# Gated delta-rule attention with low-rank expert feed-forward blocks in fp32

A Trainium2 kernel in raw Bass, and a series of changes to it. Each change is traced through the code, then its result is given.

The kernel handles 16 heads in NG = 4 groups of G = 4, and walks each group's sequence in NCH = 8 chunks of C = 64 tokens for two batches. For every group TensorE projects q, k, v and the decay into PSUM banks, ScalarE, VectorE and GpSimd turn them into convolved and decayed operands, and `run_slots` then overlaps the step of one chunk with the scan of the chunk before it. Within a chunk TensorE forms products over six levels and inverts the triangular pair matrix by doubling, with ScalarE and VectorE moving each partial result from PSUM to SBUF. Buffers such as `kq`, `ks`, `tt` and `aq` have two slots chosen by chunk parity. Every hand-over between engines is a semaphore count such as `kb_ready`, `n_ready`, `tm_ready` or `tt_ready`, and the four `*_free` semaphores form a barrier between groups.

## The inputs

The reference program's inputs, by name, type and shape:

~~~text
L0_attn_hidden_states: float32 [2, 512, 256]
L0_attn_Wq: float32 [256, 2048]
L0_attn_Wk: float32 [256, 2048]
L0_attn_Wv: float32 [256, 2048]
L0_attn_conv_q: float32 [4, 1, 2048]
L0_attn_conv_k: float32 [4, 1, 2048]
L0_attn_conv_v: float32 [4, 1, 2048]
L0_attn_Wb: float32 [256, 16]
L0_attn_Wfa: float32 [256, 128]
L0_attn_Wfb: float32 [128, 2048]
L0_attn_Wga: float32 [256, 128]
L0_attn_Wgb: float32 [128, 2048]
L0_attn_A_log: float32 [1, 1, 16, 1]
L0_attn_dt_bias: float32 [2048]
L0_attn_rms_scale: float32 [128]
L0_attn_Wo: float32 [2048, 256]
L0_ffn_W_base: float32 [256, 256]
L0_ffn_b_base: float32 [256]
L0_ffn_A_s: float32 [256, 16]
L0_ffn_B_s: float32 [16, 256]
L0_ffn_A_r: float32 [6, 256, 16]
L0_ffn_B_r: float32 [6, 16, 256]
L0_ffn_W_router: float32 [256, 6]
L0_ffn_b_router: float32 [6]
~~~

## The kernel

This version passes the check below. Parts that the changes do not touch are left out, as marked.

~~~python
from contextlib import ExitStack
import numpy as np
import concourse.bass as bass
from concourse import mybir
ALU = mybir.AluOpType
ACT = mybir.ActivationFunctionType
F32 = mybir.dt.float32
U8 = mybir.dt.uint8
AX = mybir.AxisListType
ds = bass.ds
P = 128
B, S, HID = 2, 512, 256
H, D = 16, 128
TAPS = 4
E, R, TOP = 6, 16, 2
T = B * S
C = 64
NCH = S // C
KT = HID // P
G = 4
NG = H // G
UN = G * P
HU = UN // 2
LEVELS = [1 << l for l in range(C.bit_length() - 1)]
NL = len(LEVELS)
LN_EXP = "natural_log_exp_and_others"
SILU_TANH = "silu_and_others"
EPS_L2, EPS_RMS, EPS_LN = 1e-6, 1e-5, 1e-5
SCALE = float(D) ** -0.5
SOFT_MAX = 40.0
RW = (1 + E) * R
NROW = RW + 1
DT = 3 * TAPS
ITEMS = G * B
HALF = NCH // 2
GATE_BANKS = (5, 7)
UC = G * C
HC = UC // 2
TT0, NMAT0, AQ0 = 0, 1, NL + 1
def build(nc, a, out):
    ctx = ExitStack()
    with ctx:
        def sb(name, shape):
            return ctx.enter_context(nc.sbuf_tensor(name, shape, F32))
        def sems(names):
            return [ctx.enter_context(nc.semaphore(x)) for x in names.split()]
        psum = ctx.enter_context(nc.psum_tensor("psum", [P, 8, 512], F32))
# ... lines 48 to 51 left out
        masks = ctx.enter_context(nc.sbuf_tensor("masks", [P, NL, HU], U8))
        eps = sb("eps", [P, 2])
        region = sb("region", [P, 10 * UN])
        def part(k, n=1):
            return region[:, k * UN:(k + n) * UN]
# ... lines 57 to 63 left out
        PADW = TAPS - 1 + S
# ... lines 65 to 93 left out
        sm = sb("sm", [P, 3, NCH])
        faT = sb("faT", [P, T])
        gaT = sb("gaT", [P, NCH, B, C])
        beta16 = sb("beta16", [H, T])
        btok = sb("btok", [P, NCH, H])
        gw = sb("gw", [P, 3, KT, G * D])
        gfb = sb("gfb", [P, G * D])
        ggb = sb("ggb", [P, G * D])
        gwo = sb("gwo", [P, G, HID])
        gsel = sb("gsel", [H, G])
        qkv = sb("qkv", [P, 3, G, B, S])
        flat_q = qkv[:, 0].rearrange("p g b s -> p (g b s)")
        wfa, wga = (flat_q[:, i * KT * D:(i + 1) * KT * D].rearrange("p (k r) -> p k r", k=KT) for i in range(2))
        wbeta = flat_q[:, 2 * KT * D:2 * KT * D + KT * H].rearrange("p (k r) -> p k r", k=KT)
        fmasks = qkv[:, 1].rearrange("p g b s -> p (g b s)")[:, 0:NL * C].rearrange("p (l n) -> p l n", l=NL)
        dec = sb("dec", [P, G, B, S])
        kq = sb("kq", [P, 2, 2, UN])
        vtap = [kq[:, 0, 0], kq[:, 0, 1], kq[:, 1, 0]]
        ks = sb("ks", [P, 2, UN])
        kraw = sb("kraw", [P, 2, UN])
        tots = [es] + [sb(f"tot{h}", [P, UN // h])[:, :] for h in LEVELS[1:]]
        gamma = sb("gamma", [P, 2, UN // C])
        pairs = sb("pairs", [P, NL + 3, UC])
        tt = pairs[:, TT0:TT0 + 2]
        nmat = pairs[:, NMAT0:NMAT0 + NL]
        aq = pairs[:, AQ0:AQ0 + 2]
        fmat = sb("fmat", [P, NL - 1, UC])
        state = sb("state", [P, B, UN])
        ssq = sb("ssq", [P, 3, G])
        mhalf = sb("mhalf", [P, G])
        eps_sum = sb("eps_sum", [P, G])
        in_x, in_small, in_ffn, in_low, in_group, in_wo, stored = sems("in_x in_small in_ffn in_low in_group in_wo stored")
        const_ready, ident_ready, pool_chain, dve_chain, act_chain = sems("const_ready ident_ready pool_chain dve_chain act_chain")
        rows_done, chan_ready, nega_ready = sems("rows_done chan_ready nega_ready")
        ln_centred, ln_rstd, ln_ready, ln_tr, hT_act, hT_dve = sems("ln_centred ln_rstd ln_ready ln_tr hT_act hT_dve")
        f_low, f_sub, f_exp, f_hw, f_hwT, f_hwTs, f_out, x_ready = sems("f_low f_sub f_exp f_hw f_hwT f_hwTs f_out x_ready")
        low_done, low_copied, beta_done, beta_exp, beta_ready, beta_turned, beta_copied = sems("low_done low_copied beta_done beta_exp beta_ready beta_turned beta_copied")
        pe_free, dve_free, act_free, pool_free = sems("pe_free dve_free act_free pool_free")
        gprep, wos_ready, state_zero = sems("gprep wos_ready state_zero")
        q_done, k_done, v_done, f_done, b_done, n_done = sems("q_done k_done v_done f_done b_done n_done")
        sq_ready, z_ready, z_exp, z_ln, sp_ready, dec_ready = sems(
            "sq_ready z_ready z_exp z_ln sp_ready dec_ready")
        n_ln, r_ready, normed, conv_chain, conved, v_taps, v_chain, gate_done, gated = sems(
            "n_ln r_ready normed conv_chain conved v_taps v_chain gate_done gated")
        kb_ready, es_ready, kraw_ready, qraw_ready, vs_ready, kq_ready = sems(
            "kb_ready es_ready kraw_ready qraw_ready vs_ready kq_ready")
        diag_done, diag_ready, level_done, updated, n_ready = sems("diag_done diag_ready level_done updated n_ready")
        t0_done, ti_ready = sems("t0_done ti_ready")
        y_done, f_ready, tm_done, tm_ready, tt_done, tt_ready = sems("y_done f_ready tm_done tm_ready tt_done tt_ready")
        vt_done, kst_done, kst_ready = sems("vt_done kst_done kst_ready")
        r_done, rs_ready, u_done, us_ready, o_done = sems("r_done rs_ready u_done us_ready o_done")
        sdec_ready, s_done, state_ready = sems("sdec_ready s_done state_ready")
        osq_ready, ssq_ready, rms_chain, rms_ready, og_ready, on_ready = sems(
            "osq_ready ssq_ready rms_chain rms_ready og_ready on_ready")
        ot_done, ot_ready, wo_done, x_added = sems("ot_done ot_ready wo_done x_added")
        block = ctx.enter_context(nc.Block())
        def by_batch(ap):
            return [ap[b].rearrange("(c i) d -> i c d", i=C) for b in range(B)]
        def chunk(buf, c):
            return buf[:, :, :, ds(c * C, C)]
        def gbi(ap):
            return ap.rearrange("p (g b i) -> p g b i", g=G, b=B)
        def gd(ap):
            return ap.rearrange("p (g d) -> p g d", g=G)
        def half(ap, h, upper):
            if len(ap.shape) == 3:
                return ap.rearrange("p a (n t) -> p a n t", t=2 * h)[:, :, :, upper * h:upper * h + h]
            return ap.rearrange("p (n t) -> p n t", t=2 * h)[:, :, upper * h:upper * h + h]
        def blocks(ap, h):
            return ap.rearrange("p (n t) -> p n t", t=h)
        def unit(ap, u):
            return ap[:, u * P:(u + 1) * P]
        def rows(b):
            return slice(b * C, (b + 1) * C)
        def cell(ap, b, u):
            return ap[b * C:(b + 1) * C, u * C:(u + 1) * C]
        def tokens(b, u):
            return slice(u * P + b * C, u * P + (b + 1) * C)
        def pair(first, second):
            return pairs[:, first:second + 1:second - first]
        def spread(ap, n):
            return ap.rearrange("p (m o) -> p m o", o=1).broadcast_to((ap.shape[0], ap.shape[1], n))
        N_FFN = 8 + KT - 1
        N_SMALL = 6
        N_LOW = 3
        N_GROUP = 5
        @block.sync
        def _(eng):
# ... lines 182 to 194 left out
            TH = TAPS * H
            for dst, src in (
# ... lines 197 to 200 left out
                    (rows2[TH + H:TH + H + 1, :], a["rms_scale"].rearrange("(a d) -> a d", a=1)),
                    (negA[:, :], a["A_log"].rearrange("a b h c -> (a b c) h").broadcast_to((P, H)))):
                eng.dma_start(dst, src).then_inc(in_small, 16)
            for dst, src in ((wfa, a["Wfa"]), (wga, a["Wga"]), (wbeta, a["Wb"])):
                eng.dma_start(dst, src.rearrange("(k p) r -> p k r", p=P)).then_inc(in_low, 16)
            def group_weights(g):
                cols = ds(g * (G * D), G * D)
                for i, w in enumerate(("Wq", "Wk", "Wv")):
                    eng.dma_start(gw[:, i], a[w].rearrange("(k p) r -> p k r", p=P)[:, :, cols]).then_inc(in_group, 16)
                eng.dma_start(gfb[:, :], a["Wfb"][:, cols]).then_inc(in_group, 16)
                eng.dma_start(ggb[:, :], a["Wgb"][:, cols]).then_inc(in_group, 16)
            def output_weights(g):
                eng.dma_start(gwo[:, :, :],
                              a["Wo"].rearrange("(h p) n -> p h n", p=P)[:, ds(g * G, G), :]).then_inc(in_wo, 16)
            group_weights(0)
            output_weights(0)
            with eng.Fori(1, NG) as g:
                eng.wait_ge(gate_done, NCH * g)
                group_weights(g)
                eng.wait_ge(pe_free, g + 1)
                output_weights(g)
            eng.wait_ge(x_ready, 2)
            for b in range(B):
                eng.dma_start(by_batch(out)[b], x[b * C:(b + 1) * C, :, :]).then_inc(stored, 16)
            eng.wait_ge(stored, 16 * B)
        def move_hT(f, kt, i):
            src = bank[2 * kt + i]
            if f == 1:
                return (hT[:, kt].rearrange("p (b c i) -> p c b i", b=B, c=NCH)[:, i * HALF:(i + 1) * HALF],
                        src[:, :].rearrange("p (c b i) -> p c b i", b=B, c=HALF))
            return hT[:, kt, i * 512:(i + 1) * 512], src[:, :]
        def run_slots(eng, slot, g):
            n0 = g * NCH
            slot(g, n0, 0, 0, scan=False)
            with eng.Fori(0, NCH // 2 - 1) as w:
                slot(g, n0 + 2 * w + 1, 2 * w + 1, 1)
                slot(g, n0 + 2 * w + 2, 2 * w + 2, 0)
            slot(g, n0 + NCH - 1, NCH - 1, 1, following=False)
            slot(g, n0 + NCH, NCH, 0, step=False, following=False)
        def barrier(eng, own, g):
            for s in (pe_free, dve_free, act_free, pool_free):
                if s is not own:
                    eng.wait_ge(s, g + 1)
        @block.gpsimd
        def _(eng):
# ... lines 246 to 249 left out
            eng.memset(eps_sum[:, :], EPS_RMS * D / (SCALE * SCALE))
            eng.memset(ident[:, :], 0.0).then_inc(pool_chain, 1)
            eng.wait_ge(pool_chain, 1)
            eng.affine_select(out=ident[:, :], in_=ident[:, :], compare_op=ALU.not_equal, fill=1.0,
# ... lines 254 to 257 left out
            for b in range(B):
                eng.tensor_copy(
                    id64[rows(b), :].rearrange("p (u i) -> p u i", u=G),
                    ident[rows(b), rows(b)].rearrange("p (o i) -> p o i", o=1).broadcast_to((C, G, C))).then_inc(pool_chain, 1)
                eng.wait_ge(pool_chain, 3 + b)
            def level_mask(l, base, step, mult):
                h = LEVELS[l]
                v = fmasks[:, l, :].rearrange("p (n t) -> p n t", t=h)
                return eng.affine_select(out=v, in_=v, compare_op=ALU.is_ge, fill=0.0, base=base,
                                         pattern=[[step, P // (2 * h)], [0, h]], channel_multiplier=mult)
# ... lines 268 to 286 left out
            eng.drain().then_inc(pool_free, 1)
            def slot(g, n, c, p, step=True, scan=True, following=True):
                if scan:
                    eng.wait_ge(ssq_ready, n)
                    eng.tensor_tensor(ssq[:, 1], ssq[:, 0], eps_sum[:, :], ALU.add).then_inc(rms_chain, 1)
                    eng.wait_ge(rms_chain, n)
                    eng.tensor_tensor(ssq[:, 2], ssq[:, 1], mhalf[:, :], ALU.pow).then_inc(rms_ready, 1)
# ... lines 294 to 308 left out
        def _(eng):
            chain = [0]
            def link(ins):
                chain[0] += 1
                ins.then_inc(act_chain, 1)
                eng.wait_ge(act_chain, chain[0])
            def layer_norm(f):
                for k in range(2):
                    i = slice(k * HALF, (k + 1) * HALF)
                    eng.wait_ge(ln_centred, 2 * f + k + 1)
                    for c in range(k * HALF, (k + 1) * HALF):
                        last = eng.activation(junk[:, c], hn[:, c], ACT.Square, accum_out=st[:, 2, c:c + 1])
                    link(last)
                    link(eng.activation(st[:, 3, i], st[:, 2, i], ACT.Ln, bias=eps[:, 1:2], scale=1.0 / HID))
                    eng.activation(st[:, 4, i], st[:, 3, i], ACT.Exp, scale=-0.5).then_inc(ln_rstd, 1)
                for i in range(2):
                    eng.wait_ge(ln_tr, 4 * f + 2 * i + 1)
                    eng.activation(*move_hT(f, 0, i), ACT.Copy).then_inc(hT_act, 1)
            def feed_forward(j):
                eng.wait_ge(f_sub, j + 1)
                eng.activation(gt[:, :, :], lg[:, :, :], ACT.Exp).then_inc(f_exp, 1)
                for i in range(2):
                    eng.wait_ge(f_hwT, 2 * j + i + 1)
                    eng.activation(hwT[:, i * HALF:(i + 1) * HALF, :].rearrange("p c t -> p (c t)"),
                                   bank[6 + i][0:NROW, :], ACT.Copy).then_inc(f_hwTs, 1)
# ... lines 334 to 336 left out
            link(eng.activation(negA[:, :], negA[:, :], ACT.Exp))
            eng.activation(negA[:, :], negA[:, :], ACT.Copy, scale=-1.0).then_inc(nega_ready, 1)
            layer_norm(0)
            feed_forward(0)
# ... lines 341 to 351 left out
            for i in range(2):
                eng.wait_ge(beta_turned, i + 1)
                eng.activation(beta16[:, i * HALF * P:(i + 1) * HALF * P], bank[i][0:H, :], ACT.Copy,
                               scale=-1.0).then_inc(beta_copied, 1)
            eng.drain().then_inc(act_free, 1)
            def item(g, hh, b):
                j = hh * B + b
                i = g * ITEMS + j
                eng.wait_ge(q_done, i + 1)
                if j:
                    eng.wait_ge(n_done, 2 * i)
                eng.activation(sq[:, 0], bank[0][:, :], ACT.Square).then_inc(sq_ready, 1)
                eng.wait_ge(k_done, i + 1)
                eng.activation(sq[:, 1], bank[1][:, :], ACT.Square).then_inc(sq_ready, 1)
                for t in range(2):
                    eng.wait_ge(n_done, 2 * i + t + 1)
                    if j:
                        eng.wait_ge(normed, 2 * i - 1 + t)
# ... lines 370 to 372 left out
                if j:
                    decays(i - 1, *divmod(j - 1, B))
                eng.wait_ge(v_done, i + 1)
                if j:
                    eng.wait_ge(v_chain, (TAPS - 1) * i)
# ... lines 378 to 387 left out
            def decays(i, hh, b):
                eng.wait_ge(sp_ready, i + 1)
                eng.activation(dec[:, hh, b], sp, ACT.Exp, scale=gnegA[:, hh:hh + 1]).then_inc(dec_ready, 1)
            def head(n, c):
                eng.activation(gbi(kraw[:, 0]), chunk(qkv[:, 1], c), ACT.Silu).then_inc(kraw_ready, 1)
                eng.activation(gbi(kraw[:, 1]), chunk(qkv[:, 0], c), ACT.Silu).then_inc(qraw_ready, 1)
                eng.activation(gbi(es), chunk(dec, c), ACT.Copy).then_inc(es_ready, 1)
            def fill_tt(p):
                eng.activation(tt[:, p], id64[:, :], ACT.Copy).then_inc(ti_ready, 1)
            def slot(g, n, c, p, step=True, scan=True, following=True):
                m, q = n - 1, 1 - p
                def inverse(l):
                    h = LEVELS[l]
                    if l < NL - 1:
                        eng.wait_ge(tm_done, (NL - 2) * n + l)
                        eng.activation(half(tmat, h, 0), blocks(bank[3][:, 0:HC], h), ACT.Copy).then_inc(tm_ready, 1)
                    eng.wait_ge(tt_done, (NL - 1) * n + l)
                    eng.activation(half(tt[:, p], h, 1), blocks(bank[2][:, 0:HC], h), ACT.Copy).then_inc(
                        tt_ready, 2 if l == 1 else 1)
                def gates(*chunks):
                    if not scan:
                        for gc in chunks:
                            eng.wait_ge(gate_done, NCH * g + gc + 1)
                            eng.activation(gate[:, gc], bank[GATE_BANKS[gc % 2]][:, :], ACT.Tanh, scale=0.5).then_inc(gated, 1)
                def decay_state(b):
                    for u in range(G):
                        last = eng.activation(unit(sdec[:, b], u), unit(state[:, b], u), ACT.Copy,
                                              scale=gamma[:, q, u * B + b:u * B + b + 1])
                    last.then_inc(sdec_ready, 1)
                if scan:
                    eng.wait_ge(state_ready, B * m + g + 1)
                    eng.wait_ge(updated, NL * n)
                    decay_state(0)
                    eng.wait_ge(r_done, n)
                    eng.activation(rs, bank[4][:, :], ACT.Copy).then_inc(rs_ready, 1)
                if step:
                    eng.wait_ge(t0_done, n + 1)
                    eng.activation(tmat, bank[3][:, UC:2 * UC], ACT.Copy).then_inc(tm_ready, 2)
                if scan:
                    decay_state(1)
# ... lines 428 to 469 left out
            with eng.Fori(0, NG) as g:
                n0 = g * NCH
                barrier(eng, act_free, g)
                eng.wait_ge(gprep, g + 1)
                for hh in range(G):
                    for b in range(B):
# ... lines 476 to 489 left out
        def _(eng):
            def layer_norm(f):
                for i in range(2):
                    eng.wait_ge(ln_ready, 2 * f + i + 1)
                    for kt in range(KT):
                        for c in range(HALF):
                            last = eng.transpose(bank[2 * kt + i][:, c * P:(c + 1) * P],
                                                 hn[:, i * HALF + c, kt * P:(kt + 1) * P], ident[:, :])
                        last.then_inc(ln_tr, 1)
                eng.wait_ge(hT_act, 2 * f + 2)
                eng.wait_ge(hT_dve, 2 * f + 2)
# ... lines 501 to 531 left out
            eng.transpose(bank[4][:, 0:P], rows1[:, :], ident[:, :])
            eng.transpose(bank[5][:, 0:nrow2], rows2[0:nrow2, :], ident[0:nrow2, 0:nrow2]).then_inc(rows_done, 1)
            layer_norm(0)
            eng.wait_ge(chan_ready, 1)
# ... lines 536 to 553 left out
            for c in range(NCH):
                last = eng.transpose(bank[c // HALF][0:H, (c % HALF) * P:(c % HALF + 1) * P], btok[:, c, :], ident[:, :])
                if c % HALF == HALF - 1:
                    last.then_inc(beta_turned, 1)
            eng.wait_ge(beta_copied, 2)
            eng.wait_ge(const_ready, 1)
            eng.drain().then_inc(pe_free, 1)
            def project(g, hh, b):
                j = hh * B + b
                i = g * ITEMS + j
                cols = slice(hh * D, (hh + 1) * D)
                toks = slice(b * S, (b + 1) * S)
                def columns(t, freed, value, done):
                    if j:
                        eng.wait_ge(freed, value)
                    for kt in range(KT):
                        last = eng.matmul(bank[t][:, :], gw[:, t, kt, cols], hT[:, kt, toks],
                                          start=(kt == 0), stop=(kt == KT - 1))
                    last.then_inc(done, 1)
                columns(0, normed, 2 * i - 1, q_done)
                columns(1, normed, 2 * i, k_done)
                for t in range(2):
                    eng.wait_ge(sq_ready, 2 * i + t + 1)
                    if j:
                        eng.wait_ge(n_ln, 2 * i - 1 + t)
                    eng.matmul(bank[5 + t][:, :], ones[:, :], sq[:, t], start=True, stop=True).then_inc(n_done, 1)
                columns(2, v_taps, i, v_done)
                if j:
                    eng.wait_ge(sp_ready, i)
                eng.matmul(bank[3][:, :], gfb[:, cols], faT[:, toks], start=True, stop=True).then_inc(f_done, 1)
            def level_products(n, p, l):
                h = LEVELS[l]
                if l == 0:
                    eng.wait_ge(kq_ready, n + 1)
                    eng.wait_ge(kb_ready, n + 1)
                else:
                    eng.wait_ge(updated, NL * n + l)
                o = bank[l % 2][:, 0:UC].rearrange("p (a u n t) -> p a u n t", a=2, u=G, t=h)
                for u in range(G):
                    for b in range(B):
                        last = eng.matmul(o[rows(b), :, u], ks[:, p, tokens(b, u)],
                                          half(kq[:, p, :, tokens(b, u)], h, 1), start=True, stop=True)
                last.then_inc(level_done, 1)
            def head_beta(c):
                for u in range(G):
                    last = eng.matmul(unit(bank[6], u), gsel[:, u:u + 1].broadcast_to((H, P)),
                                      beta16[:, ds(c * P, P)],
                                      start=True, stop=True)
                last.then_inc(b_done, 1)
            def head_diagonal(n, p):
                eng.wait_ge(kb_ready, n + 1)
                eng.wait_ge(qraw_ready, n + 1)
                for u in range(G):
                    for b in range(B):
                        last = eng.matmul(cell(bank[1][:, UC:2 * UC], b, u), ks[:, p, tokens(b, u)],
                                          kraw[:, 1, tokens(b, u)], start=True, stop=True)
                last.then_inc(diag_done, 1)
            def slot(g, n, c, p, step=True, scan=True, following=True):
                m, q = n - 1, 1 - p
                def level(l):
                    level_products(n, p, l)
                def invert_pairs():
                    eng.wait_ge(const_ready, 1)
                    eng.wait_ge(n_ready, NL * n + 1)
                    for u in range(G):
                        for b in range(B):
                            last = eng.matmul(cell(bank[3][:, UC:2 * UC], b, u), cell(tt[:, p], b, u), id64[rows(b), 0:C],
                                              start=True, stop=True)
                    last.then_inc(t0_done, 1)
                def inverse_y(l):
                    h = LEVELS[l]
                    eng.wait_ge(const_ready, 1)
                    eng.wait_ge(n_ready, NL * n + l + 1)
                    eng.wait_ge(tm_ready, NL * n + l + 1)
                    o = bank[3][:, HC:UC].rearrange("p (u n t) -> p u n t", u=G, t=h)
                    for u in range(G):
                        for b in range(B):
                            last = eng.matmul(o[rows(b), u], cell(nmat[:, l], b, u), half(cell(tmat, b, u), h, 0),
                                              start=True, stop=True)
                    last.then_inc(y_done, 1)
                def inverse_t(l):
                    h = LEVELS[l]
                    eng.wait_ge(const_ready, 1)
                    eng.wait_ge(f_ready, NL * n + l + 1)
                    if l > 1:
                        eng.wait_ge(tt_ready, NL * n + l)
                    if l < NL - 1:
                        o = bank[3][:, 0:HC].rearrange("p (u n t) -> p u n t", u=G, t=h)
                        for u in range(G):
                            for b in range(B):
                                last = eng.matmul(o[rows(b), u], cell(tt[:, p], b, u), half(cell(fmat[:, l - 1], b, u), h, 0),
                                                  start=True, stop=True)
                        last.then_inc(tm_done, 1)
                    o = bank[2][:, 0:HC].rearrange("p (u n t) -> p u n t", u=G, t=h)
                    for u in range(G):
                        for b in range(B):
                            last = eng.matmul(o[rows(b), u], cell(fmat[:, l - 1], b, u), half(cell(tt[:, p], b, u), h, 1),
                                              start=True, stop=True)
                    last.then_inc(tt_done, 1)
                def gates(*chunks):
                    if not scan:
                        for gc in chunks:
                            if gc >= 2:
                                eng.wait_ge(gated, NCH * g + gc - 1)
                            eng.matmul(bank[GATE_BANKS[gc % 2]][:, :], gaT[:, gc].rearrange("p b i -> p (b i)"), ggb[:, :],
                                       start=True, stop=True).then_inc(gate_done, 1)
                if scan:
                    eng.wait_ge(state_ready, B * m + g + 1)
                    eng.wait_ge(updated, NL * n)
                    for u in range(G):
                        for b in range(B):
                            last = eng.matmul(unit(bank[4], u)[rows(b), :], kq[:, q, 0, tokens(b, u)], unit(state[:, b], u),
                                              start=False, stop=True, skip_group_check=True)
                    last.then_inc(r_done, 1)
# ... lines 668 to 727 left out
                gates(6)
                if scan:
                    eng.wait_ge(on_ready, n)
                    eng.wait_ge(state_ready, B * n + g + 1)
                    for u in range(G):
                        last = eng.transpose(unit(bank[7], u), unit(og, u), ident[:, :])
                    last.then_inc(ot_done, 1)
                if step:
                    inverse_y(4)
                gates(7)
                if following:
                    if scan:
                        eng.wait_ge(state_ready, B * n + g + 1)
                    head_beta(c + 1)
                if step:
                    inverse_t(4)
                    eng.wait_ge(updated, NL * n + NL)
                    if scan:
                        eng.wait_ge(ot_ready, n)
                    else:
                        eng.wait_ge(gated, NCH * g + NCH)
                    for u in range(G):
                        last = eng.transpose(unit(bank[7], u), unit(ks[:, p], u), ident[:, :])
                    last.then_inc(kst_done, 1)
                if following:
                    head_diagonal(n + 1, q)
                if step:
                    inverse_y(5)
                if scan:
                    eng.wait_ge(ot_ready, n)
                    for u in range(G):
                        last = eng.matmul(bank[5][:, 0:HID], unit(oT, u), gwo[:, u, :], start=(u == 0), stop=(u == G - 1))
                    last.then_inc(wo_done, 1)
                if step:
                    inverse_t(5)
                if following:
                    level_products(n + 1, q, 0)
                if step and scan:
                    eng.wait_ge(x_added, n)
            with eng.Fori(0, NG) as g:
                barrier(eng, pe_free, g)
                eng.wait_ge(in_group, 16 * N_GROUP * g + 16 * N_GROUP)
                eng.wait_ge(gprep, g + 1)
                for hh in range(G):
                    for b in range(B):
                        project(g, hh, b)
                last_item = ITEMS * g + ITEMS
                eng.wait_ge(n_ln, 2 * last_item)
                head_beta(0)
                eng.wait_ge(normed, 2 * last_item)
                eng.wait_ge(v_taps, last_item)
                eng.wait_ge(sp_ready, last_item)
                head_diagonal(g * NCH, 0)
                level_products(g * NCH, 0, 0)
                eng.wait_ge(wos_ready, g + 1)
                run_slots(eng, slot, g)
                eng.drain().then_inc(pe_free, 1)
            layer_norm(2)
            feed_forward(1)
        @block.vector
        def _(eng):
            chain = [0]
            def link(ins):
                chain[0] += 1
                ins.then_inc(dve_chain, 1)
                eng.wait_ge(dve_chain, chain[0])
            def layer_norm(f):
                tiles = [slice(i * HALF, (i + 1) * HALF) for i in range(2)]
                for i in tiles:
                    link(eng.tensor_reduce(st[:, 0, i], x[:, i, :], AX.X, ALU.add))
                    link(eng.tensor_scalar(st[:, 1, i], st[:, 0, i], 1.0 / HID, None, ALU.mult))
                    eng.tensor_tensor(hn[:, i], x[:, i, :], spread(st[:, 1, i], HID), ALU.subtract).then_inc(ln_centred, 1)
                for k, i in enumerate(tiles):
                    eng.wait_ge(ln_rstd, 2 * f + k + 1)
                    eng.tensor_tensor(hn[:, i], hn[:, i], spread(st[:, 4, i], HID), ALU.mult).then_inc(ln_ready, 1)
                for i in range(2):
                    eng.wait_ge(ln_tr, 4 * f + 2 * i + 2)
                    eng.tensor_copy(*move_hT(f, 1, i)).then_inc(hT_dve, 1)
# ... lines 806 to 859 left out
            eng.wait_ge(beta_ready, 1)
            eng.drain().then_inc(dve_free, 1)
            def item(g, hh, b):
                j = hh * B + b
# ... lines 864 to 866 left out
                def conv(tap):
                    for t in range(2):
                        o = qkv[:, t, hh, b, :]
                        src = pad[:, t, tap:tap + S]
                        w = gchan[:, t * TAPS + tap, hh:hh + 1]
                        if tap == 0:
                            last = eng.tensor_scalar(o, src, w, None, ALU.mult)
                        else:
                            eng.wait_ge(conv_chain, chained * i + 2 * (tap - 1) + t + 1)
                            last = eng.scalar_tensor_tensor(out=o, in0=src, scalar=w, in1=o, op0=ALU.mult, op1=ALU.add)
                        last.then_inc(conv_chain if tap < TAPS - 1 else conved, 1)
                for t in range(2):
                    if j:
                        eng.wait_ge(conved, 2 * i - 1 + t)
                    eng.wait_ge(r_ready, 2 * i + t + 1)
                    eng.tensor_tensor(pad[:, t, TAPS - 1:], bank[t][:, :], rr[:, t], ALU.mult).then_inc(normed, 1)
                eng.wait_ge(normed, 2 * i + 2)
                conv(0)
                eng.wait_ge(f_done, i + 1)
                if j:
                    eng.wait_ge(z_ln, i)
# ... lines 888 to 894 left out
            def decays(n, p, l):
# ... lines 896 to 900 left out
                else:
                    eng.wait_ge(diag_ready, n + 1)
                    eng.wait_ge(ti_ready, n + 1)
                eng.wait_ge(level_done, NL * n + l + 1)
                eng.tensor_tensor(half(kq[:, p], h, 1), half(kq[:, p], h, 1),
                                  lower.rearrange("p (a n o) -> p a n o", a=1, o=1).broadcast_to((P, 2, nb, h)), ALU.mult)
                eng.tensor_tensor(half(ks[:, p], h, 0), half(ks[:, p], h, 0), spread(upper, h), ALU.mult)
                eng.tensor_tensor(tots[l + 1] if l < NL - 1 else gamma[:, p], lower, upper, ALU.mult).then_inc(updated, 1)
            def keep_pairs(n, p, l):
                h = LEVELS[l]
                if l == 0:
                    o = pair(TT0 + p, AQ0 + p)
                else:
                    o = pair(NMAT0 + l, AQ0 + p)
                mask = masks[:, l].rearrange("p (a n t) -> p a n t", a=2, t=h)
                eng.copy_predicated(half(o, h, 1), mask,
                                    bank[l % 2][:, 0:UC].rearrange("p (a n t) -> p a n t", a=2, t=h)).then_inc(n_ready, 1)
            def head(n, p):
                eng.wait_ge(kraw_ready, n + 1)
                eng.wait_ge(qraw_ready, n + 1)
                eng.wait_ge(es_ready, n + 1)
                eng.tensor_tensor(kq[:, p], kraw[:, :, :], es.rearrange("p (o i) -> p o i", o=1).broadcast_to((P, 2, UN)),
                                  ALU.mult).then_inc(kq_ready, 1)
                eng.wait_ge(b_done, n + 1)
                eng.tensor_tensor(ks[:, p], kraw[:, 0], bank[6][:, :], ALU.mult).then_inc(kb_ready, 1)
                eng.wait_ge(diag_done, n + 1)
                eng.tensor_tensor(aq[:, p], id64[:, :], bank[1][:, UC:2 * UC], ALU.mult).then_inc(diag_ready, 1)
            def slot(g, n, c, p, step=True, scan=True, following=True):
                m, q = n - 1, 1 - p
                def level(l):
                    decays(n, p, l)
                def keep(l):
                    keep_pairs(n, p, l)
                def inverse(l):
                    h = LEVELS[l]
                    eng.wait_ge(y_done, (NL - 1) * n + l)
                    lower = [half(v, h, 0) for v in (fmat[:, l - 1], id64[:, :])]
                    eng.tensor_tensor(lower[0], lower[1], blocks(bank[3][:, HC:UC], h), ALU.add).then_inc(
                        f_ready, 2 if l == 1 else 1)
                if step:
                    level(1)
                    keep(1)
                    level(2)
                    keep(2)
                    inverse(1)
                    level(3)
                    keep(3)
                    inverse(2)
                if scan:
                    eng.wait_ge(sdec_ready, B * n)
                    eng.wait_ge(s_done, n)
                    for b in range(B):
                        eng.tensor_tensor(state[:, b], sdec[:, b], bank[6 + b][:, :], ALU.add).then_inc(state_ready, 1)
                    eng.wait_ge(osq_ready, n)
                    eng.tensor_reduce(ssq[:, 0], gd(osq), AX.X, ALU.add).then_inc(ssq_ready, 1)
                    eng.scalar_tensor_tensor(out=og, in0=gate[:, ds(c - 1, 1), :].rearrange("p a d -> p (a d)"),
                                             scalar=1.0, in1=bank[5][:, :], op0=ALU.add, op1=ALU.mult).then_inc(og_ready, 1)
                if step:
                    level(4)
                    keep(4)
                    inverse(3)
                    level(5)
                    keep(5)
                    inverse(4)
                if following:
                    head(n + 1, q)
                if step:
                    inverse(5)
                if scan:
                    eng.wait_ge(wo_done, n)
                    v = x[:, ds(c - 1, 1), :].rearrange("p a d -> p (a d)")
                    eng.tensor_tensor(v, v, bank[5][:, 0:HID], ALU.add).then_inc(x_added, 1)
                if following:
                    decays(n + 1, q, 0)
                    keep_pairs(n + 1, q, 0)
            with eng.Fori(0, NG) as g:
                barrier(eng, dve_free, g)
                heads = ds(g * G, G)
                eng.memset(pad[:, :, 0:TAPS - 1], 0.0)
                eng.tensor_copy(gchan[:, :, :], chan[:, :, heads])
                eng.tensor_copy(gnegA[:, :], negA[:, heads])
                eng.tensor_copy(gsel[:, :], ident[0:H, heads]).then_inc(gprep, 1)
                eng.memset(state[:, :, :], 0.0).then_inc(state_ready, 1)
                eng.wait_ge(gprep, g + 1)
                for hh in range(G):
                    for b in range(B):
                        item(g, hh, b)
                eng.wait_ge(in_wo, 16 * g + 16)
                eng.tensor_scalar(gwo[:, :, :], gwo[:, :, :], rmsc[:, :], -0.5 * float(D) ** 0.5, ALU.mult, ALU.mult).then_inc(wos_ready, 1)
                head(g * NCH, 0)
                decays(g * NCH, 0, 0)
                keep_pairs(g * NCH, 0, 0)
                run_slots(eng, slot, g)
                eng.drain().then_inc(dve_free, 1)
            layer_norm(2)
            feed_forward(1)
_PRE = {"L0_attn_hidden_states": "x"}
_INS = ["L0_attn_hidden_states", "L0_attn_Wq", "L0_attn_Wk", "L0_attn_Wv", "L0_attn_conv_q", "L0_attn_conv_k",
# ... lines 999 to 1001 left out
def kernel(**inputs):
# ... lines 1003 to 1008 left out
    for name in _INS:
# ... lines 1010 to 1012 left out
        aps[short] = nc.dram_tensor(f"in_{name}", v.shape, _mybir.dt.from_np(v.dtype), kind="ExternalInput").ap()
    out = nc.dram_tensor("out", (B, S, HID), F32, kind="ExternalOutput").ap()
# ... lines 1015 to 1018 left out
~~~

## The check

Each version is built for the chip and then run in the instruction-level simulator with its race detector on. The run must end, and the outputs must be finite and agree with the reference within bounds. A version can fail by a data race (a PSUM bank conflict among them), a semaphore race, a deadlock, NaN or inf, wrong values, a read of memory that it has not written, or a refusal by the build. The simulator fills memory that was never written with NaN and refuses most reads of bytes that still belong to an earlier tile.

## Change 1, to the kernel above

~~~diff
--- before.py
+++ after.py
@@ -773,7 +773,6 @@
                         project(g, hh, b)
                 last_item = ITEMS * g + ITEMS
                 eng.wait_ge(n_ln, 2 * last_item)
-                head_beta(0)
                 eng.wait_ge(normed, 2 * last_item)
                 eng.wait_ge(v_taps, last_item)
                 eng.wait_ge(sp_ready, last_item)
~~~

The change removes the `head_beta(0)` call that TensorE makes before the first chunk of each group. Two things are to be checked: whether `b_done` still reaches the `n + 1` for which `head` waits on every chunk, and whether `bank[6]` holds the current group's chunk-0 beta when `head(g * NCH, 0)` multiplies it into `ks`.

`head` waits for `b_done` at `n + 1` on every chunk. `run_slots` calls `slot` with `following` true for c = 0 to 6, so `head_beta(c + 1)` adds seven increments per group, for chunks 1 to 7. NCH is 8, and the increment for chunk 0 came from the removed call. In group 0, VectorE's `head(g * NCH, 0)` needs `b_done` at 1, and the first `head_beta` call left stands inside `slot`.

TensorE has to get to that slot. It first calls `head_diagonal(g * NCH, 0)`, which opens with `eng.wait_ge(kb_ready, n + 1)`, here 1. The increment of `kb_ready` hangs on the multiplication into `ks[:, p]`, and that stands behind the `b_done` wait in VectorE's `head`. TensorE holds with `kb_ready` at 0, VectorE holds with `b_done` at 0, and each needs the other to move.

At the second place, `project` wrote `bank[5 + t]`, which is `bank[6]` at t = 1, with a sum of squares instead of beta. That second fault is never reached, because the multiplication cannot start.

Verdict: it deadlocks.

Result: the version deadlocked.

~~~text
DeadlockException: Deadlock detected!
simulate(): machine quiescent with 9 timeline(s) still parked — deadlock:
  Core 0: PE waits for DVE, DVE waits for PE.
  The program has branches, so an instruction said to be still to come may never run.
  Core 0: PE is stuck at I-1579 (EventSemaphore, just before kernel.py:608): kb_ready (Sem164) is 0 and must be >= 1. DVE I-3522 (TensorTensor, kernel.py:924) would add 1, but DVE is stuck at it; 3 more instructions would add to it.
  Core 0: DVE is stuck at I-3522 (TensorTensor, kernel.py:924): b_done (Sem147) is 0 and must be >= 1. PE I-1792 (Matmult, kernel.py:599) would add 1, but comes 178 instructions after I-1579, where PE is stuck; 2 more instructions would add to it.
[cut]
~~~

## Change 2, to the kernel above

~~~diff
--- before.py
+++ after.py
@@ -617,7 +617,7 @@
                     eng.wait_ge(n_ready, NL * n + 1)
                     for u in range(G):
                         for b in range(B):
-                            last = eng.matmul(cell(bank[3][:, UC:2 * UC], b, u), cell(tt[:, p], b, u), id64[rows(b), 0:C],
+                            last = eng.matmul(cell(bank[2][:, 0:UC], b, u), cell(tt[:, p], b, u), id64[rows(b), 0:C],
                                               start=True, stop=True)
                     last.then_inc(t0_done, 1)
                 def inverse_y(l):
@@ -625,7 +625,7 @@
                     eng.wait_ge(const_ready, 1)
                     eng.wait_ge(n_ready, NL * n + l + 1)
                     eng.wait_ge(tm_ready, NL * n + l + 1)
-                    o = bank[3][:, HC:UC].rearrange("p (u n t) -> p u n t", u=G, t=h)
+                    o = bank[2][:, UC:UC + HC].rearrange("p (u n t) -> p u n t", u=G, t=h)
                     for u in range(G):
                         for b in range(B):
                             last = eng.matmul(o[rows(b), u], cell(nmat[:, l], b, u), half(cell(tmat, b, u), h, 0),
~~~

The change moves the output of `invert_pairs` to `bank[2][:, 0:UC]` and that of `inverse_y` to `bank[2][:, UC:UC + HC]`. Two things are to be checked: whether the ScalarE copy into `tmat` after `t0_done` reads the columns `invert_pairs` writes, and whether VectorE's `inverse` reads after `y_done` the columns `inverse_y` writes.

`invert_pairs` now fills columns 0 to 255 of `bank[2]`, while the copy after `t0_done` still reads `bank[3][:, UC:2 * UC]`. `inverse_y` fills columns 256 to 383 of `bank[2]`, while VectorE's `inverse` still reads `bank[3][:, HC:UC]`. Both readers take old contents of `bank[3]`. Those wrong values would be compared only once the run has ended; a collision comes earlier.

ScalarE's `inverse(1)` makes two copies: first `tmat`, raising `tm_ready`, then `bank[2][:, 0:HC]` into `tt`. TensorE's `inverse_y(2)` waits for `tm_ready` and `n_ready`, both at 6n + 3. `tm_ready` has 2 from the `t0_done` copy and 1 from the first copy of `inverse(1)`, so it is satisfied before the second copy. `n_ready` gets there in `keep(2)`, which VectorE runs before its own `inverse(1)`.

So `inverse_y(2)` may write `bank[2]` while that second copy reads it. Its `tt_ready` is awaited in `inverse_t(2)`. The Trainium skill, "PSUM — Partial Sum Buffer", says disjoint columns of one bank in the same quadrant still collide, so this is a data race.

Verdict: it fails with a data race.

Result: the version failed with a data race.

~~~text
PsumBankConflict: PSUM bank conflict (core 0): Activation READ(psum) and the earlier PE WRITE(psum) both use PSUM bank 2, partitions 0-31, and nothing orders them: the earlier instruction is PE instruction #297 and engine Activation is only synchronized with PE instructions through #289. Two engines may not access one 2048-byte PSUM bank within the same 32-partition quadrant at the same time, reads included and whether or not their bytes overlap (here partitions 0-63 on PE and 0-127 on Activation): the bank is one single-ported RAM per partition and the hardware does not arbitrate. On trn2 the NEFF runs to completion and NRT reports TRAINIUM_NC_ERROR_TYPE_PSUM_COLLISION (NRT_EXEC_COMPLETED_WITH_ERR, code 1004), a colliding read can return corrupted data and a colliding Activation or DVE write is mostly dropped; measured for every pairing of a PE write, an Activation read or write and a DVE read or write in one block, clean across quadrants and across banks. Order the two with a semaphore wait, or put them on different banks. (neuron-cc's scheduler fences such pairs, in a pass concourse does not run; Tile serializes the accesses to each PSUM bank.)
[cut]
~~~

## Change 3, to the kernel above

~~~diff
--- before.py
+++ after.py
@@ -100,7 +100,6 @@
         gfb = sb("gfb", [P, G * D])
         ggb = sb("ggb", [P, G * D])
         gwo = sb("gwo", [P, G, HID])
-        gsel = sb("gsel", [H, G])
         qkv = sb("qkv", [P, 3, G, B, S])
         flat_q = qkv[:, 0].rearrange("p g b s -> p (g b s)")
         wfa, wga = (flat_q[:, i * KT * D:(i + 1) * KT * D].rearrange("p (k r) -> p k r", k=KT) for i in range(2))
@@ -110,6 +109,8 @@
         kq = sb("kq", [P, 2, 2, UN])
         vtap = [kq[:, 0, 0], kq[:, 0, 1], kq[:, 1, 0]]
         ks = sb("ks", [P, 2, UN])
+        bb = sb("bb", [P, 2, UN])
+        beta_rows = nc.dram_tensor("beta_rows", (NG * NCH, UN), F32, kind="Internal").ap()
         kraw = sb("kraw", [P, 2, UN])
         tots = [es] + [sb(f"tot{h}", [P, UN // h])[:, :] for h in LEVELS[1:]]
         gamma = sb("gamma", [P, 2, UN // C])
@@ -130,7 +131,9 @@
         low_done, low_copied, beta_done, beta_exp, beta_ready, beta_turned, beta_copied = sems("low_done low_copied beta_done beta_exp beta_ready beta_turned beta_copied")
         pe_free, dve_free, act_free, pool_free = sems("pe_free dve_free act_free pool_free")
         gprep, wos_ready, state_zero = sems("gprep wos_ready state_zero")
-        q_done, k_done, v_done, f_done, b_done, n_done = sems("q_done k_done v_done f_done b_done n_done")
+        q_done, k_done, v_done, f_done, n_done = sems("q_done k_done v_done f_done n_done")
+        in_beta = sems("in_beta_even in_beta_odd")
+        beta_stored, = sems("beta_stored")
         sq_ready, z_ready, z_exp, z_ln, sp_ready, dec_ready = sems(
             "sq_ready z_ready z_exp z_ln sp_ready dec_ready")
         n_ln, r_ready, normed, conv_chain, conved, v_taps, v_chain, gate_done, gated = sems(
@@ -212,13 +215,31 @@
             def output_weights(g):
                 eng.dma_start(gwo[:, :, :],
                               a["Wo"].rearrange("(h p) n -> p h n", p=P)[:, ds(g * G, G), :]).then_inc(in_wo, 16)
+            def written_beta(n, c):
+                eng.dma_start(bb[:, c % 2], beta_rows[ds(n, 1), :].broadcast_to((P, UN))).then_inc(in_beta[c % 2], 16)
+            def group_beta(g, following):
+                n0 = g * NCH
+                eng.wait_ge(dve_free, g + 1)
+                for c in range(2):
+                    written_beta(n0 + c, c)
+                for c in range(2, NCH):
+                    eng.wait_ge(kb_ready, n0 + c - 1)
+                    written_beta(n0 + c, c)
+                    if following and c == 2:
+                        eng.wait_ge(gate_done, NCH * g + NCH)
+                        group_weights(g + 1)
             group_weights(0)
             output_weights(0)
-            with eng.Fori(1, NG) as g:
-                eng.wait_ge(gate_done, NCH * g)
-                group_weights(g)
-                eng.wait_ge(pe_free, g + 1)
-                output_weights(g)
+            eng.wait_ge(beta_copied, 2)
+            for g in range(NG):
+                eng.dma_start(beta_rows[g * NCH:(g + 1) * NCH, :].rearrange("c (u m) -> u c m", u=G),
+                              beta16[g * G:(g + 1) * G, :].rearrange("u (c m) -> u c m", c=NCH)).then_inc(beta_stored, 16)
+            eng.wait_ge(beta_stored, 16 * NG)
+            with eng.Fori(0, NG - 1) as g:
+                group_beta(g, True)
+                eng.wait_ge(pe_free, g + 2)
+                output_weights(g + 1)
+            group_beta(NG - 1, False)
             eng.wait_ge(x_ready, 2)
             for b in range(B):
                 eng.dma_start(by_batch(out)[b], x[b * C:(b + 1) * C, :, :]).then_inc(stored, 16)
@@ -594,12 +615,6 @@
                         last = eng.matmul(o[rows(b), :, u], ks[:, p, tokens(b, u)],
                                           half(kq[:, p, :, tokens(b, u)], h, 1), start=True, stop=True)
                 last.then_inc(level_done, 1)
-            def head_beta(c):
-                for u in range(G):
-                    last = eng.matmul(unit(bank[6], u), gsel[:, u:u + 1].broadcast_to((H, P)),
-                                      beta16[:, ds(c * P, P)],
-                                      start=True, stop=True)
-                last.then_inc(b_done, 1)
             def head_diagonal(n, p):
                 eng.wait_ge(kb_ready, n + 1)
                 eng.wait_ge(qraw_ready, n + 1)
@@ -735,10 +750,6 @@
                 if step:
                     inverse_y(4)
                 gates(7)
-                if following:
-                    if scan:
-                        eng.wait_ge(state_ready, B * n + g + 1)
-                    head_beta(c + 1)
                 if step:
                     inverse_t(4)
                     eng.wait_ge(updated, NL * n + NL)
@@ -773,7 +784,6 @@
                         project(g, hh, b)
                 last_item = ITEMS * g + ITEMS
                 eng.wait_ge(n_ln, 2 * last_item)
-                head_beta(0)
                 eng.wait_ge(normed, 2 * last_item)
                 eng.wait_ge(v_taps, last_item)
                 eng.wait_ge(sp_ready, last_item)
@@ -921,8 +931,8 @@
                 eng.wait_ge(es_ready, n + 1)
                 eng.tensor_tensor(kq[:, p], kraw[:, :, :], es.rearrange("p (o i) -> p o i", o=1).broadcast_to((P, 2, UN)),
                                   ALU.mult).then_inc(kq_ready, 1)
-                eng.wait_ge(b_done, n + 1)
-                eng.tensor_tensor(ks[:, p], kraw[:, 0], bank[6][:, :], ALU.mult).then_inc(kb_ready, 1)
+                eng.wait_ge(in_beta[p], 8 * n + 16 - 8 * p)
+                eng.tensor_tensor(ks[:, p], kraw[:, 0], bb[:, p], ALU.mult).then_inc(kb_ready, 1)
                 eng.wait_ge(diag_done, n + 1)
                 eng.tensor_tensor(aq[:, p], id64[:, :], bank[1][:, UC:2 * UC], ALU.mult).then_inc(diag_ready, 1)
             def slot(g, n, c, p, step=True, scan=True, following=True):
@@ -978,8 +988,7 @@
                 heads = ds(g * G, G)
                 eng.memset(pad[:, :, 0:TAPS - 1], 0.0)
                 eng.tensor_copy(gchan[:, :, :], chan[:, :, heads])
-                eng.tensor_copy(gnegA[:, :], negA[:, heads])
-                eng.tensor_copy(gsel[:, :], ident[0:H, heads]).then_inc(gprep, 1)
+                eng.tensor_copy(gnegA[:, :], negA[:, heads]).then_inc(gprep, 1)
                 eng.memset(state[:, :, :], 0.0).then_inc(state_ready, 1)
                 eng.wait_ge(gprep, g + 1)
                 for hh in range(G):
~~~

The change replaces the `head_beta` matmuls with beta rows stored to DRAM and loaded by broadcast DMA into a double-buffered `bb`. Two things are to be checked: whether the `in_beta` and `kb_ready` waits order each `bb` load against its reader and the reuse of its slot, and whether TensorE's reads of `ks` finish before `head` overwrites it without `b_done`.

`written_beta` loads row n into `bb[:, c % 2]` and adds 16 to `in_beta[c % 2]`. NCH = 8 is even, so p is the parity of n, and `8 * n + 16 - 8 * p` gives 16, 16, 32, 32: one full load per use. A load for chunk c waits for `kb_ready` at `n0 + c - 1`, raised by the multiplication of chunk c - 2, the slot's last reader. Chunks 0 and 1 wait for `dve_free` at g + 1. `beta_stored` at `16 * NG` covers all four stores to DRAM. The `gate_done` wait after chunk 2's load needs only slot 0, whose rows are loaded.

`head(n + 1, q)` overwrites `ks[:, q]`, the slot of chunk n - 1. Before it, VectorE's `inverse(4)` waits for `y_done` from `inverse_y(4)` of slot n. Of TensorE's matmuls, only those of `gates(7)`, which read `gaT` and `ggb`, stood between that and `head_beta(c + 1)`; the `state_ready` wait there was on a count that VectorE itself raises earlier in the slot. The Trainium skill, "TensorE: Matmul & The Clock Gate", has matmuls complete in program order, so the earlier reads of `ks` are over. For a group's first chunk, `barrier` waits for `pe_free`.

Verdict: it passes the check.

Result: the version passed the check.
